# A change to a kernel

A Trainium2 kernel in raw Bass. Each change is traced through the code before it is run; then its result is given, and at the end why.

## The inputs

From the reference program:

~~~python
kernel_name = 'mk_early_fusion_d1_tok_img768_r4_2cabc1'
~~~

The reference program's inputs, by name, type and shape:

~~~text
x: float32 [8, 3, 96, 96]
txt: float32 [8, 512, 192]
L0_tok_W: float32 [192, 768]
L0_tok_b: float32 [192]
L0_attn_Wq: float32 [192, 192]
L0_attn_Wk: float32 [192, 192]
L0_attn_Wv: float32 [192, 192]
L0_attn_Wo: float32 [192, 192]
L0_attn_gammas: float32 [3]
L0_attn_gn_weight: float32 [192]
L0_attn_gn_bias: float32 [192]
L0_ffn_router_w: float32 [16, 192]
L0_ffn_w1: float32 [192, 3072]
L0_ffn_w2: float32 [3072, 192]
~~~

## The kernel

This version passes the check below. Parts that the changes do not touch are left out, as marked.

~~~python
from contextlib import ExitStack
import concourse.bass as bass
from concourse import mybir
F32 = mybir.dt.float32
F32R = mybir.dt.float32r
ALU = mybir.AluOpType
ACT = mybir.ActivationFunctionType
AX = mybir.AxisListType
P = 128
B = 8
D = 192
IMG = 36
TXT = 512
L = IMG + TXT
NT = -(-L // P)
LAST = L - (NT - 1) * P
HALF = L // 2
H = 3
HD = D // H
KT = 6
EPS = 1e-5
NEG = -3.0e38
SUMS = 64
KEY_LAST = SUMS + NT - 1
LX = (NT - 1) * P + KEY_LAST
WIDTH = [LX - I * P for I in range(NT)]
OFF = [sum(WIDTH[:I]) for I in range(NT)]
PW = sum(WIDTH)
E = 16
EW = [128] * 8 + [256] * 8
TILE_E = [e for e in range(E) for _ in range(EW[e] // P)]
NW = len(TILE_E)
LAST_OF = [max(k for k in range(NW) if TILE_E[k] == e) for e in range(E)]
TOPK = 8
W1_SHARE = NW * P // B
W2_PART = NW // 4
CREDIT = 1
QK_W, V_W, O_W, R_W = 512, 256, D, E
AW = QK_W + V_W + O_W + R_W
DECAY_L = 127 + L + 1
def rows(I):
    return P if I < NT - 1 else LAST
def nth(b, per, k):
    return b * per + k
def early_fusion(nc, patches, txt, tok_w, tok_b, gammas, gn_w, gn_b, attn_w, w1, w2, out):
    ctx = ExitStack()
    phase_a, staging = ExitStack(), ExitStack()
    def sb(name, shape, dt=F32, scope=ctx):
        return scope.enter_context(nc.sbuf_tensor(name, shape, dt))
    def sem(name):
        return ctx.enter_context(nc.semaphore(name))
    with ctx:
        h = sb("h", [P, B, NT, D])
        ident = sb("ident", [P, P])
        ps = ctx.enter_context(nc.psum_tensor("ps", [P, 8, 512], F32))
        psf = ps[:, :, :].rearrange("p b n -> p (b n)")
        def sg(name, shape, dt=F32):
            return sb(name, shape, dt, staging)
# ... lines 59 to 69 left out
        def sa(name, shape, dt=F32):
            return sb(name, shape, dt, phase_a)
        decay = sa("decay", [P, H, L])
        xn = sa("xn", [P, NT, 256])
# ... lines 74 to 88 left out
        ot = sa("ot", [P, 2, L])
        y01_hi, y01_lo, y2 = sa("y01_hi", [P, L], F32R), sa("y01_lo", [P, L], F32R), sa("y2", [P, L], F32R)
# ... lines 91 to 94 left out
        rstd = sa("rstd", [P, NT])
        st6b, mvb, vepsb, rstdb = sa("st6b", [P, NT, 6]), sa("mvb", [P, NT, 2]), sa("vepsb", [P, NT]), sa("rstdb", [P, NT])
        nmr, nmrb = sa("nmr", [P, NT]), sa("nmrb", [P, NT])
# ... lines 98 to 106 left out
        gscale, gshift, gtmp = sa("gscale", [P, 2]), sa("gshift", [P, 2]), sa("gtmp", [P, 2])
# ... lines 108 to 124 left out
        decay_rows = nc.dram_tensor("decay_rows", [H, P * DECAY_L], F32).ap()
        x2_dram = nc.dram_tensor("x2_dram", [B, P, 3 * L], F32).ap()
        comb_dram = nc.dram_tensor("comb_dram", [B, E, L], F32).ap()
# ... lines 128 to 133 left out
        ln1_var, ln1_rstd, ln1_normed, xn_ready = sem("ln1_var"), sem("ln1_rstd"), sem("ln1_normed"), sem("xn_ready")
# ... lines 135 to 137 left out
        v_done, v_copied = sem("v_done"), sem("v_copied")
        s_done, decayed, nm_ready = sem("s_done"), sem("decayed"), sem("nm_ready")
# ... lines 140 to 144 left out
        y_coeff, y_hi, y_lo = sem("y_coeff"), sem("y_hi"), sem("y_lo")
# ... lines 146 to 148 left out
        comb_ready, ct_done, ct_copied, ct_stored = sem("comb_ready"), sem("ct_done"), sem("ct_copied"), sem("ct_stored")
# ... lines 150 to 158 left out
        def apart(eng, name):
            eng.sem_inc(tick[name], 1)
        def iterations(eng, body):
            body(0, tail=False, router=False, more=True)
            body(1, tail=True, router=False, more=True)
            with eng.Fori(2, B - 1) as b:
                body(b, tail=True, router=True, more=True)
            body(B - 1, tail=True, router=True, more=False)
        def end_of_phase_a(eng):
            eng.drain().then_inc(phase, 1)
            eng.wait_ge(phase, 5)
        def tokens(ap, b, I):
            return ap[:rows(I), bass.ds(b, 1), I, :].rearrange("p a d -> p (a d)")
        @block.sync
        def _(sp):
            def load_h(b0, b1, s):
                src = txt[b0:b1]
                sp.dma_start(h[IMG:P, b0:b1, 0, :], src[:, 0:P - IMG, :].rearrange("b p d -> p b d")).then_inc(s, 16)
                for I in range(1, NT - 1):
                    lo = I * P - IMG
                    sp.dma_start(h[:, b0:b1, I, :], src[:, lo:lo + P, :].rearrange("b p d -> p b d")).then_inc(s, 16)
                sp.dma_start(h[0:LAST, b0:b1, NT - 1, :], src[:, TXT - LAST:TXT, :].rearrange("b p d -> p b d")).then_inc(s, 16)
# ... lines 181 to 197 left out
            def store_x2(u):
                sp.wait_ge(x2_lo, nth(u, 3, 3))
                sp.dma_start(x2_dram[bass.ds(u, 1), :, :].rearrange("a p n -> p (a n)"),
                             x2[:, :, :].rearrange("p c n -> p (c n)").bitcast(F32)).then_inc(x2_stored, 16)
            def store_ct(u):
                sp.wait_ge(ct_copied, CREDIT + nth(u, 1, 1))
                sp.dma_start(comb_dram[bass.ds(u, 1), :, :].rearrange("a e n -> e (a n)"),
                             ct[:, 0:L]).then_inc(ct_stored, 16)
            def load_x2(b):
                if b:
                    sp.wait_ge(ld_x2, 16 * b)
                sp.dma_start(x2_all[:, b, :, :].bitcast(F32), x2_dram[b].rearrange("p (c n) -> p c n", c=3)).then_inc(ld_x2, 16)
            def body(b, tail, router, more):
                sp.wait_ge(w1_split, nth(b, 1, 1))
                if more:
                    sp.dma_start(w1_raw, w1[:, :, bass.ds((b + 1) * W1_SHARE, W1_SHARE)]).then_inc(ld_w1, 16)
                else:
                    sp.dma_start(w2_first, w2[:, 0:W2_PART, :]).then_inc(ld_w2, 16)
                if router:
                    store_x2(b - 2)
                    store_ct(b - 2)
# ... lines 219 to 240 left out
            def gates(b, first, end=E):
                for e in range(first, end):
                    last = LAST_OF[(e - 4) % E] + 1
                    sp.wait_ge(gated, nth(b, NW, last) if e >= 4 else nth(b - 1, NW, last))
                    src = comb_dram[bass.ds(b, 1), e, :].rearrange("a n -> (a n)").partition_broadcast(P)
                    sp.dma_start(gate[e % 4][:, :, :].rearrange("p a n -> p (a n)"), src).then_inc(ld_gate[e % 4], 16)
            def store_out(b):
                sp.wait_ge(out_ready, nth(b, 2, 2))
                dst = out[bass.ds(b, 1), :, :].rearrange("a n d -> (a n) d")
                src = h[:, bass.ds(b, 1), :, :].rearrange("p a t d -> p (a t) d")
                sp.dma_start(dst[0:(NT - 1) * P, :].rearrange("(t p) d -> p t d", p=P), src[:, 0:NT - 1, :]).then_inc(out_stored, 16)
                sp.dma_start(dst[(NT - 1) * P:L, :], src[0:LAST, NT - 1, :]).then_inc(out_stored, 16)
# ... lines 253 to 262 left out
        def _(pool):
# ... lines 264 to 277 left out
            def rstd_of(b, var_sem, rs, m2, ve, nmean, ready):
                pool.wait_ge(var_sem, nth(b, 1, 1))
                pool.tensor_tensor(rs[:, :], ve[:, :], neg_half[:, :], ALU.pow)
                pool.tensor_tensor(nmean[:, :], zeros[:, :], m2[:, :, 0], ALU.subtract)
                pool.drain()
                pool.tensor_tensor(nmean[:, :], nmean[:, :], rs[:, :], ALU.mult).then_inc(ready, 1)
            def twice(b, normed, dst, ready):
                pool.wait_ge(normed, nth(b, 1, 1))
                apart(pool, "pool")
                pool.tensor_copy(dst[:, :, D:256], dst[:, :, P:D]).then_inc(ready, 1)
# ... lines 288 to 304 left out
            def gn_coefficients(t):
                pool.wait_ge(gn_var, nth(t, 1, 1))
                pool.tensor_tensor(grstd[:, :], gvar[:, :], neg_half[:, 0:2], ALU.pow)
                pool.drain()
                pool.tensor_tensor(gscale[:, :], grstd[:, :], gnw[:, :], ALU.mult)
                pool.drain()
                pool.tensor_tensor(gsub[:, :], gtot[:, :, 0], gscale[:, :], ALU.mult)
                pool.drain()
                pool.tensor_tensor(gshift[:, :], gnb[:, :], gsub[:, :], ALU.subtract).then_inc(y_coeff, 1)
            def second_norm(u):
                rstd_of(u, ln2_var, rstdb, mvb, vepsb, nmrb, ln2_rstd)
                twice(u, ln2_normed, xn2, xn2_ready)
            def body(b, tail, router, more):
                if router:
                    second_norm(b - 2)
                if more:
                    rstd_of(b + 1, ln1_var, rstd, mv, veps, nmr, ln1_rstd)
                halve_w1(b)
                if tail:
                    gn_coefficients(b - 1)
                if more:
                    twice(b + 1, ln1_normed, xn, xn_ready)
            iterations(pool, body)
            gn_coefficients(B - 1)
# ... lines 329 to 342 left out
        def _(sc_eng):
            a = sc_eng
            def copy(dst, src):
                return a.activation(dst, src, ACT.Copy)
            a.wait_ge(ld_aw, 16)
            copy(aw_hi[:, :, :], aw_raw[:, :, :]).then_inc(aw_hi_ready, 1)
            a.wait_ge(emb_done, 1)
            a.activation(emb[:, 0, :], ps[:, 0, 0:B * IMG], ACT.Identity, bias=tokb[:, 0:1])
            a.activation(emb[0:HD, 1, :], ps[0:HD, 1, 0:B * IMG], ACT.Identity, bias=tokb[0:HD, 1:2]).then_inc(emb_copied, 1)
            def norm_apply(b, rs, nmean, rs_ready, dst, normed):
                a.wait_ge(rs_ready, nth(b, 1, 1))
                for I in range(NT):
                    r = rows(I)
                    last = a.activation(dst[:r, I, 0:D], tokens(h, b, I), ACT.Identity, bias=nmean[:r, I:I + 1],
                                        scale=rs[:r, I:I + 1])
                last.then_inc(normed, 1)
            def x_hi(b):
                a.wait_ge(xt_ext, nth(b, 2, 1))
                copy(xa_hi[:, :], psf[:, 0:LX]).then_inc(xt_hi, 1)
                a.wait_ge(xt_ext, nth(b, 2, 2))
                copy(xb[:, :], psf[:, 1024:1024 + LX]).then_inc(xt_hi, 1)
            def halves(bank):
                return ps[:, bank:bank + 2, 0:HALF]
            def two(ap):
                return ap.rearrange("p (a n) -> p a n", a=2)
            def scale_probs(b):
                a.wait_ge(den_ready, nth(b, 1, 1))
                for I in range(2):
                    t = pr[0][:, OFF[I]:OFF[I] + WIDTH[I]]
                    last = a.activation(t, t, ACT.Copy, scale=inv_den[0][:, I:I + 1])
                last.then_inc(probs_scaled, 1)
            def qk_round(b, tiles):
                for i, (dst, bank) in enumerate(((q01_hi, 6), (k01_hi, 4), (q2, 0), (k2_hi, 2))):
                    if i not in tiles:
                        continue
                    a.wait_ge(qk_done, nth(b, 4, i + 1))
                    copy(two(dst[:, :]), halves(bank)).then_inc(qk_hi, 1)
            def v_copy(b, parts):
                for i, (bank, t0, n) in enumerate(((5, 0, 2), (4, 2, 2), (3, 4, 1))):
                    if i not in parts:
                        continue
                    r = P if n == 2 else KEY_LAST
                    a.wait_ge(v_done, nth(b, 3, i + 1))
                    src = ps[:r, bank, 0:256 * n].rearrange("p (t d) -> p t d", t=n)
                    copy(v[:r, t0:t0 + n, 0:HD], src[:, :, 0:HD])
                    copy(v[:r, t0:t0 + n, P + HD:3 * P], src[:, :, HD:256]).then_inc(v_copied, 1)
            def exps(b, hh, tiles=range(NT)):
                s = hh % 2
                if hh == 0 and not (isinstance(b, int) and b == 0):
                    a.wait_ge(pt_done, nth(b - 1, 4 * H, 4 * H))
                for I in tiles:
                    if I == 0:
                        a.wait_ge(nm_ready, nth(b, 2 * H, 2 * hh + 1))
                    elif I == 1:
                        a.wait_ge(nm_ready, nth(b, 2 * H, 2 * hh + 2))
                        a.activation(zero_score[s][:, :], nm[s][:, :], ACT.Exp)
                    r = rows(I)
                    cols = slice(OFF[I], OFF[I] + WIDTH[I])
                    last = a.activation(pr[s][:r, cols], sc[s][:r, cols], ACT.Exp, bias=nm[s][:r, I:I + 1],
                                        accum_out=row_sum[s][:r, I:I + 1])
                    if I == NT - 1:
                        last.then_inc(exp_done, 1)
            def pt_copy(b, hh, groups=(0, 1, 2, 3)):
                for g in groups:
                    a.wait_ge(pt_done, nth(b, 4 * H, 4 * hh + g + 1))
                    if g == 0:
                        last = copy(pt[:KEY_LAST, 0, :], ps[:KEY_LAST, 5, :])
                    elif g == 1:
                        copy(pt[:KEY_LAST, 1, 0:LAST], ps[:KEY_LAST, 4, 0:LAST])
                        last = copy(pt[:, 1, 64:64 + 3 * P], ps[:, 4, 64:64 + 3 * P])
                    elif g == 2:
                        last = copy(pt[:, 2, :], ps[:, 5, :])
                    else:
                        last = copy(pt[:, 3, 0:3 * P], ps[:, 4, 0:3 * P])
                    last.then_inc(pt_copied, 1)
            def o_copy(b, i):
                a.wait_ge(o_done, nth(b, 2, i + 1))
                if i == 0 and not (isinstance(b, int) and b == 0):
                    a.wait_ge(y_lo, nth(b - 1, 2, 1))
                tail = 64 * i
                copy(ot[:, i, 0:512], ps[:, 6, :])
                copy(ot[:, i, 512:L], ps[:, 7, tail:tail + LAST]).then_inc(o_copied, 1)
            def y_round(t, parts=(0, 1)):
                if 0 in parts:
                    a.wait_ge(y_coeff, nth(t, 1, 1))
                for i in parts:
                    dst = (y01_hi, y2)[i]
                    a.activation(dst[:, :], ot[:, i, :], ACT.Identity, bias=gshift[:, i:i + 1], scale=gscale[:, i:i + 1])
                    a.activation(ot[:, i, :], ot[:, i, :], ACT.Identity, bias=gshift[:, i:i + 1],
                                 scale=gscale[:, i:i + 1]).then_inc(y_hi, 1)
            def x2_round(t, bank):
                a.wait_ge(x2t_done, nth(t, 3, 1))
                a.wait_ge(x2_stored, CREDIT + 16 * t)
                copy(x2[:, 0, 512:L], ps[:, bank, X2_AT:X2_AT + LAST])
                copy(x2[:, 2, 512:L], ps[:, bank, X2_AT + 64:X2_AT + 64 + LAST]).then_inc(x2_hi, 1)
                a.wait_ge(x2t_done, nth(t, 3, 2))
                copy(x2[:, 0, 0:512], ps[:, 6, :]).then_inc(x2_hi, 1)
                a.wait_ge(x2t_done, nth(t, 3, 3))
                copy(x2[:, 2, 0:512], ps[:, 7, :]).then_inc(x2_hi, 1)
            def logits_copy(t):
                a.wait_ge(lg_done, nth(t, 1, 1))
                copy(lt[:, 0:L].rearrange("p (a n) -> p a n", a=2), ps[0:E, 6:8, 0:HALF]).then_inc(lt_copied, 1)
            def logits_exp(t):
                a.wait_ge(l_sub, nth(t, 1, 1))
                a.activation(lexp[:, :, :], lsub[:, :, :], ACT.Exp).then_inc(l_exp, 1)
            def comb_copy(t, bank):
                a.wait_ge(ct_done, nth(t, 1, 1))
                a.wait_ge(ct_stored, CREDIT + 16 * t)
                copy(ct[:, 0:512], ps[0:E, bank, :])
                copy(ct[:, 512:NT * P], ps[0:E, bank + 1, 0:P]).then_inc(ct_copied, 1)
            def body(b, tail, router, more):
                t, u = b - 1, b - 2
                qk_round(b, (0,))
                if tail:
                    scale_probs(t)
                qk_round(b, (1, 2, 3))
                if tail:
                    pt_copy(t, 2)
                if router:
                    norm_apply(u, rstdb, nmrb, ln2_rstd, xn2, ln2_normed)
                exps(b, 0, (0,))
                if tail:
                    o_copy(t, 1)
                exps(b, 0, (1, 2, 3, 4))
                if router:
                    x2_round(u, 1)
                exps(b, 1, (0,))
                v_copy(b, (0,))
                exps(b, 1, (1,))
                v_copy(b, (1,))
                exps(b, 1, (2,))
                v_copy(b, (2,))
                exps(b, 1, (3, 4))
                if router:
                    logits_copy(u)
                pt_copy(b, 0)
                if router:
                    logits_exp(u)
                if more:
                    norm_apply(b + 1, rstd, nmr, ln1_rstd, xn, ln1_normed)
                pt_copy(b, 1, (0, 1))
                if tail:
                    y_round(t, (0,))
                pt_copy(b, 1, (2, 3))
                if tail:
                    y_round(t, (1,))
                exps(b, 2, (0,))
                o_copy(b, 0)
                if not more:
                    exps(b, 2, (1, 2, 3, 4))
                if router:
                    comb_copy(u, 4 if more else 0)
                if more:
                    x_hi(b + 1)
                if more:
                    exps(b, 2, (1, 2, 3, 4))
            def drain(t, u):
                scale_probs(t)
                pt_copy(t, 2)
                o_copy(t, 1)
                y_round(t)
                norm_apply(u, rstdb, nmrb, ln2_rstd, xn2, ln2_normed)
                x2_round(u, 4)
                norm_apply(t, rstdb, nmrb, ln2_rstd, xn2, ln2_normed)
                logits_copy(u)
                logits_exp(u)
                x2_round(t, 4)
                logits_copy(t)
                comb_copy(u, 0)
                logits_exp(t)
                comb_copy(t, 4)
            for s in (x2_stored, ct_stored, ct_copied):
                a.sem_inc(s, CREDIT)
            norm_apply(0, rstd, nmr, ln1_rstd, xn, ln1_normed)
            x_hi(0)
            iterations(a, body)
            drain(B - 1, B - 2)
            end_of_phase_a(a)
            copy(w2_hi[:, 0:W2_PART, :], w2_first[:, :, 0:P])
            copy(w2_r[:, 0:W2_PART, :], w2_first[:, :, P:256]).then_inc(w2_hi_ready, 1)
            def gelu(b, k):
                a.wait_ge(up_done, nth(b, NW, k + 1))
                if k >= 3 or not isinstance(b, int) or b:
                    a.wait_ge(act_lo_ready, nth(b, NW, k - 2))
                a.activation(act[k % 3][:, :, :], ps[:, 2 * (k % 2):2 * (k % 2) + 2, 0:HALF],
                             ACT.Gelu_apprx_tanh).then_inc(gelu_done, 1)
            def act_round(b, k):
                a.wait_ge(gated, nth(b, NW, k + 1))
                if k >= 3 or not isinstance(b, int) or b:
                    a.wait_ge(down_done, nth(b, NW, k - 2))
                copy(act_hi[k % 3][:, :, :], act[k % 3][:, :, :]).then_inc(act_hi_ready, 1)
# ... lines 534 to 557 left out
        def _(dve):
# ... lines 559 to 573 left out
            dve.memset(mv[:, :, :], 1.0)
            dve.memset(xn[:, NT - 1, :], 0.0)
            dve.wait_ge(aw_hi_ready, 1)
            dve.tensor_tensor(aw_lo[:, :, :], aw_raw[:, :, :], aw_hi[:, :, :], ALU.subtract).then_inc(aw_lo_ready, 1)
            def norm_stats(b, s6, m2, ve, signal):
                norm_parts(b, s6)
                dve.drain()
                norm_join(s6, m2, ve, signal)
            def norm_parts(b, s6, tiles=range(NT)):
                for I in tiles:
                    dve.bn_stats(s6[:rows(I), I, :], tokens(h, b, I))
            def norm_join(s6, m2, ve, signal):
                for I in range(NT):
                    dve.bn_aggr(m2[:rows(I), I, :], s6[:rows(I), I, :])
                dve.drain()
                dve.tensor_scalar(ve[:, :], m2[:, :, 1], EPS, None, ALU.add).then_inc(signal, 1)
            def image_tokens(i):
                return dve.tensor_copy(h[0:IMG, 2 * i:2 * i + 2, 0, :],
                                       ps[0:IMG, 2 + i, 0:2 * D].rearrange("p (b d) -> p b d", b=2))
            dve.wait_ge(ld_h0, 16 * NT)
# ... lines 594 to 604 left out
            for I in range(NT):
                dve.memset(lower_count[:, I:I + 1], float((P - 1) * I))
            def score_padding():
                for t in (0, 1):
                    dve.memset(sc[t][:, :], NEG)
                dve.drain()
                for t in (0, 1):
                    for I in range(1, NT):
                        at = OFF[I] + WIDTH[I] - (NT - 1)
                        dve.memset(sc[t][:, at:at + I], 0.0)
            def sub(dst, src, hi):
                return dve.tensor_tensor(dst, src, hi, ALU.subtract)
            def halves(bank, p0=0):
                return ps[p0:P, bank:bank + 2, 0:HALF]
            def two(ap):
                return ap.rearrange("p (a n) -> p a n", a=2)
            def x_ext(b):
                for i, bank in enumerate((0, 2)):
                    dve.wait_ge(xt_done, nth(b, 2, i + 1))
                    dve.memset(ps[:, bank + 1, LAST:SUMS], 0.0)
                    dve.tensor_reduce(ps[:, bank + 1, SUMS:KEY_LAST],
                                      ps[:, bank, :].rearrange("p (t n) -> p t n", n=P), AX.X, ALU.add).then_inc(xt_ext, 1)
            def x_lo(b, chunks=(0, 1)):
                for c in chunks:
                    dve.wait_ge(xt_hi, nth(b, 2, c + 1))
                    if c == 0:
                        sub(xa_lo[:, :], psf[:, 0:LX], xa_hi[:, :]).then_inc(xt_lo, 1)
                    else:
                        sub(xb[HD:P, :], psf[HD:P, 1024:1024 + LX], xb[HD:P, :]).then_inc(xt_lo, 1)
            def qk_rest(b, tiles):
                for i, (dst, hi, bank) in enumerate(((q01_lo, q01_hi, 6), (k01_lo, k01_hi, 4), (q2, q2, 0), (k2_lo, k2_hi, 2))):
                    if i not in tiles:
                        continue
                    p0 = HD if dst is q2 else 0
                    dve.wait_ge(qk_hi, nth(b, 4, i + 1))
                    sub(two(dst[p0:P, :]), halves(bank, p0), two(hi[p0:P, :])).then_inc(qk_lo, 1)
            def apply_decay(b, hh):
                s = hh % 2
                for I in range(NT):
                    r, n = rows(I), L - P * I
                    if I <= 2:
                        dve.wait_ge(s_done, nth(b, 3 * H, 3 * hh + I + 1))
                        apart(dve, "dve")
                    dst, tab = sc[s][:r, OFF[I]:OFF[I] + n], decay[:r, hh, 0:n]
                    if I == 0:
                        dst, tab, src = two(dst), two(tab), ps[:, 0:2, 0:HALF]
                    elif I == 1:
                        src = ps[:, 2, 0:n]
                    else:
                        src = ps[:r, 3, S_AT[I]:S_AT[I] + n]
                    dve.tensor_tensor_reduce(out=dst, in0=src, in1=tab, scale=1.0 / 8, scalar=0.0 if I else NEG,
                                             op0=ALU.mult, op1=ALU.max,
                                             accum_out=mx[s][:r, I:I + 1]).then_inc(decayed, 1)
                    if I in (0, NT - 1):
                        dve.drain()
                        cols = slice(0, 1) if I == 0 else slice(1, NT)
                        dve.tensor_scalar(nm[s][:, cols], mx[s][:, cols], -1.0, None, ALU.mult).then_inc(nm_ready, 1)
            def normalise(b, hh):
                s = hh % 2
                dve.wait_ge(exp_done, nth(b, H, hh + 1))
                dve.tensor_tensor(den[s][:, :], zero_score[s][:, :], lower_count[:, :], ALU.mult)
                dve.drain()
                dve.tensor_tensor(den[s][:, :], den[s][:, :], row_sum[s][:, :], ALU.add)
                dve.drain()
                last = dve.reciprocal(inv_den[s][:, :], den[s][:, :])
                if hh == 2:
                    last.then_inc(den_ready, 1)
                dve.drain()
                for I in range(2 if hh == 2 else 0, NT):
                    t = pr[s][:rows(I), OFF[I]:OFF[I] + WIDTH[I]]
                    last = dve.tensor_scalar(t, t, inv_den[s][:rows(I), I:I + 1], None, ALU.mult)
                last.then_inc(probs_ready, 1)
            def gn_partial(t):
                dve.wait_ge(o_copied, nth(t, 2, 2))
                for i in range(2):
                    for j in range(2):
                        dve.bn_stats(gst[:, i, 6 * j:6 * j + 6], ot[:, i, j * HALF:(j + 1) * HALF])
                dve.drain()
                for i in range(2):
                    dve.bn_aggr(gmv[:, i, :], gst[:, i, :])
                dve.drain()
                dve.tensor_tensor(gtmp[:, :], gmv[:, :, 0], gmv[:, :, 0], ALU.mult)
                dve.drain()
                dve.tensor_tensor(gmv[:, :, 1], gmv[:, :, 1], gtmp[:, :], ALU.add).then_inc(gn_part, 1)
            def gn_variance(t):
                dve.wait_ge(gn_sum, nth(t, 1, 1))
                dve.tensor_copy(gtot[:, :, :], ps[:, 2, GN_AT:GN_AT + 4].rearrange("p (i k) -> p i k", i=2))
                dve.drain()
                dve.tensor_tensor(gtmp[:, :], gtot[:, :, 0], gtot[:, :, 0], ALU.mult)
                dve.drain()
                dve.tensor_tensor(gvar[:, :], gtot[:, :, 1], gtmp[:, :], ALU.subtract)
                dve.drain()
                dve.tensor_scalar(gvar[:, :], gvar[:, :], 0.0, EPS, ALU.max, ALU.add).then_inc(gn_var, 1)
            def y_rest(t):
                for i, (p0, lo, hi) in enumerate(((0, y01_lo, y01_hi), (HD, y2, y2))):
                    dve.wait_ge(y_hi, nth(t, 2, i + 1))
                    sub(lo[p0:P, :], ot[p0:P, i, :], hi[p0:P, :]).then_inc(y_lo, 1)
            def add_attention(t, banks, parts=(0, 1, 2)):
                for i in parts:
                    bank, t0, n = banks[i], 2 * i, (2, 2, 1)[i]
                    r = P if n == 2 else LAST
                    dve.wait_ge(wo_done, nth(t, 3, i + 1))
                    dst = h[:r, bass.ds(t, 1), t0:t0 + n, :].rearrange("p a t d -> p (a t) d")
                    src = ps[:r, bank, 0:256 * n].rearrange("p (t d) -> p t d", t=n)[:, :, 0:D]
                    dve.tensor_tensor(dst, src, dst, ALU.add).then_inc(wo_added, 1)
                dve.drain()
            def x2_rest(t, bank):
                for i in range(3):
                    dve.wait_ge(x2_hi, nth(t, 3, i + 1))
                    if i == 0:
                        sub(x2[:, 1, 512:L], ps[:, bank, X2_AT:X2_AT + LAST], x2[:, 0, 512:L])
                        last = sub(x2[HD:P, 2, 512:L], ps[HD:P, bank, X2_AT + 64:X2_AT + 64 + LAST], x2[HD:P, 2, 512:L])
                    elif i == 1:
                        last = sub(x2[:, 1, 0:512], ps[:, 6, :], x2[:, 0, 0:512])
                    else:
                        last = sub(x2[HD:P, 2, 0:512], ps[HD:P, 7, :], x2[HD:P, 2, 0:512])
                    last.then_inc(x2_lo, 1)
            def wide(ap, n):
                return ap.unsqueeze(2).broadcast_to([P, NT, n])
            def router_shift(t):
                dve.wait_ge(lgn_done, nth(t, 1, 1))
                logits = ps[:, 2, LG_AT:LG_AT + NT * E].rearrange("p (t e) -> p t e", t=NT)
                dve.tensor_reduce(lmax[:, :], logits, AX.X, ALU.max)
                dve.drain()
                dve.tensor_tensor(lsub[:, :, :], logits, wide(lmax[:, :], E), ALU.subtract).then_inc(l_sub, 1)
            def router_choose(t):
                dve.wait_ge(l_exp, nth(t, 1, 1))
                apart(dve, "dve")
                for I in range(NT):
                    dve.max(top[:, I, :], lexp[:, I, :])
                dve.drain()
                for I in range(NT):
                    dve.match_replace(left[:, I, :], top[:, I, :], lexp[:, I, :], -1.0)
                dve.tensor_reduce(tsum[:, :], top[:, :, :], AX.X, ALU.add)
                dve.drain()
                dve.reciprocal(tinv[:, :], tsum[:, :])
                dve.tensor_scalar(left[:, :, :], left[:, :, :], 0.0, None, ALU.is_lt)
                dve.drain()
                dve.tensor_tensor(chosen[:, :, :], left[:, :, :], lexp[:, :, :], ALU.mult)
                dve.drain()
                dve.tensor_tensor(comb[:, :, :], chosen[:, :, :], wide(tinv[:, :], E), ALU.mult).then_inc(comb_ready, 1)
            def body(b, tail, router, more):
                t, u = b - 1, b - 2
                if isinstance(b, int) and b == 0:
                    dve.wait_ge(ld_h, 16 * NT)
                qk_rest(b, (0,))
                if router:
                    norm_parts(u, st6b, (0, 1))
                qk_rest(b, (1,))
                if router:
                    norm_parts(u, st6b, (2, 3, 4))
                qk_rest(b, (2, 3))
                if router:
                    dve.drain()
                    norm_join(st6b, mvb, vepsb, ln2_var)
                if isinstance(b, int) and b == 0:
                    dve.wait_ge(ld_decay, 16)
                apply_decay(b, 0)
                if more:
                    norm_stats(b + 1, st6, mv, veps, ln1_var)
                apply_decay(b, 1)
                if router:
                    x2_rest(u, 1)
                normalise(b, 0)
                if tail:
                    gn_partial(t)
                normalise(b, 1)
                if tail:
                    gn_variance(t)
                if router:
                    router_shift(u)
                apply_decay(b, 2)
                if router:
                    router_choose(u)
                if tail:
                    y_rest(t)
                if more:
                    x_ext(b + 1)
                    if tail:
                        add_attention(t, (6, 7, 4), (0,))
                    x_lo(b + 1, (0,))
                    if tail:
                        add_attention(t, (6, 7, 4), (1,))
                    x_lo(b + 1, (1,))
                    if tail:
                        add_attention(t, (6, 7, 4), (2,))
                normalise(b, 2)
                if not more:
                    add_attention(t, (6, 7, 3))
            def drain(t, u):
                gn_partial(t)
                gn_variance(t)
                norm_stats(u, st6b, mvb, vepsb, ln2_var)
                y_rest(t)
                add_attention(t, (0, 1, 3))
                dve.wait_ge(ln2_rstd, nth(u, 1, 1))
                norm_stats(t, st6b, mvb, vepsb, ln2_var)
                x2_rest(u, 4)
                router_shift(u)
                x2_rest(t, 4)
                router_choose(u)
                router_shift(t)
                router_choose(t)
            x_ext(0)
            x_lo(0)
            score_padding()
            iterations(dve, body)
            drain(B - 1, B - 2)
            end_of_phase_a(dve)
            dve.wait_ge(w2_hi_ready, 1)
            sub(w2_lo[:, 0:W2_PART, :], w2_first[:, :, 0:P], w2_hi[:, 0:W2_PART, :])
            sub(w2_r[:, 0:W2_PART, HD:P], w2_first[:, :, P + HD:256], w2_r[:, 0:W2_PART, HD:P]).then_inc(w2_lo_ready, 1)
            def weigh(b, k):
                e = TILE_E[k]
                dve.wait_ge(gelu_done, nth(b, NW, k + 1))
                dve.wait_ge(ld_gate[e % 4], 16 * (b * (E // 4) + e // 4 + 1))
                dve.tensor_tensor(act[k % 3][:, :, :], act[k % 3][:, :, :], gate[e % 4][:, :, :],
                                  ALU.mult).then_inc(gated, 1)
            def act_rest(b, k):
                dve.wait_ge(act_hi_ready, nth(b, NW, k + 1))
                sub(act_lo[k % 3][:, :, :], act[k % 3][:, :, :], act_hi[k % 3][:, :, :]).then_inc(act_lo_ready, 1)
            def ffn(b, more):
                weigh(b, 2)
                for k in range(2, NW - 1):
                    weigh(b, k + 1)
                    act_rest(b, k)
                if more:
                    weigh(b + 1, 0)
                act_rest(b, NW - 1)
                if more:
# ... lines 835 to 865 left out
        def _(pe):
            def mm(dst, w, x, start, stop):
                return pe.matmul(dst, w, x, start=start, stop=stop)
            def series(dst, pairs):
                for i, (w, x) in enumerate(pairs):
                    last = mm(dst, w, x, i == 0, i == len(pairs) - 1)
                return last
            for k in range(KT):
                if k == 0:
# ... lines 875 to 888 left out
            def weights(c0, c1):
                return aw_hi[:, 0, c0:c1], aw_lo[:, 0, c0:c1], aw_hi[:, 1, c0:c1], aw_lo[:, 1, c0:c1]
            def x_transpose(b):
                pe.wait_ge(xn_ready, nth(b, 1, 1))
                if not isinstance(b, int) or b:
                    pe.wait_ge(decayed, nth(b - 1, NT * H, NT * H))
                for c in range(2):
                    for I in range(NT):
                        r = rows(I)
                        bank, at = (2 * c, I * P) if I < NT - 1 else (2 * c + 1, 0)
                        last = pe.transpose(ps[:, bank, at:at + r], xn[:r, I, c * P:(c + 1) * P], ident[:r, :r])
                    last.then_inc(xt_done, 1)
            def qk(b, tail, router):
# ... lines 902 to 916 left out
            def values(b, tail):
                ah, al, bh, bl = weights(QK_W, QK_W + V_W)
                for I in range(NT):
                    if I == 0:
                        if tail:
                            pe.wait_ge(pt_copied, nth(b - 1, 4 * H, 4 * H))
                        else:
                            pe.wait_ge(qk_lo, nth(b, 4, 2))
                    if I == NT - 1:
                        pe.wait_ge(decayed, nth(b, NT * H, 2 * NT))
                    r = P if I < NT - 1 else KEY_LAST
                    c = slice(I * P, I * P + r)
                    bank, at = (5 - I // 2, (I % 2) * 256) if I < NT - 1 else (3, 0)
                    last = series(ps[:r, bank, at:at + 256],
                                  [(xa_hi[:, c], ah), (xa_hi[:, c], al), (xa_lo[:, c], ah), (xb[:, c], bh), (xb[:, c], bl)])
                    if I in (1, 3, 4):
                        last.then_inc(v_done, 1)
            def scores(b, hh, tail, router):
# ... lines 935 to 940 left out
                for I in range(NT):
                    if hh == 0 and I < 2:
                        pe.wait_ge(qk_lo, nth(b, 4, 3 + I))
                    elif hh and I in (0, 1, 2):
                        k = (hh - 1) * NT + (1, 2, NT)[I]
                        pe.wait_ge(decayed, nth(b, NT * H, k))
                        if hh == 2 and I == 1 and router:
                            pe.wait_ge(l_sub, nth(b - 2, 1, 1))
                        if hh == 2 and I == 1 and tail:
                            pe.wait_ge(gn_var, nth(b - 1, 1, 1))
                        if hh == 2 and I == 2:
                            pe.wait_ge(v_copied, nth(b, 3, 3))
                    r, n = rows(I), L - P * I
                    q = slice(I * P, I * P + r)
# ... lines 955 to 958 left out
                    else:
                        parts = [(ps[:r, 3, S_AT[I]:S_AT[I] + n], I * P, L)]
                    for dst, m0, m1 in parts:
                        last = series(dst, [(a_[g, q], b_[g, m0:m1]) for a_, b_ in pairs])
                    if I in (0, 1, 4):
                        last.then_inc(s_done, 1)
            def gn_sums(t, head):
                if head:
                    pe.wait_ge(decayed, nth(t + 1, NT * H, NT + 2))
                pe.wait_ge(gn_part, nth(t, 1, 1))
                mm(ps[:, 2, GN_AT:GN_AT + 4], head_mean[:, :], gmv[:, :, :].rearrange("p i k -> p (i k)"), True, True).then_inc(gn_sum, 1)
            def project(t, last_free, banks):
                ah, al, bh, bl = weights(QK_W + V_W, QK_W + V_W + O_W)
                pe.wait_ge(y_lo, nth(t, 2, 2))
                for I in range(NT):
# ... lines 974 to 978 left out
                    last = series(ps[:r, bank, at:at + D],
                                  [(y01_hi[:, c], ah), (y01_hi[:, c], al), (y01_lo[:, c], ah), (y2[:, c], bh), (y2[:, c], bl)])
                    if I in (1, 3, 4):
                        last.then_inc(wo_done, 1)
            def probs_transpose(b, hh, groups=(0, 1, 2, 3)):
                s = hh % 2
                def tile(dst, I, J):
                    n = P if J < NT - 1 else KEY_LAST
                    r, at = rows(I), OFF[I] + (J - I) * P
                    return pe.transpose(dst, pr[s][:r, at:at + n], ident[:r, :r])
                for g in groups:
                    if g == 0:
                        pe.wait_ge(probs_ready, nth(b, H, hh + 1))
                        if hh == 2:
                            pe.wait_ge(probs_scaled, nth(b, 1, 1))
                        for I in range(NT - 1):
                            last = tile(ps[:KEY_LAST, 5, I * P:(I + 1) * P], I, NT - 1)
                    elif g == 1:
                        tile(ps[:KEY_LAST, 4, 0:LAST], NT - 1, NT - 1)
                        for I in range(3):
                            last = tile(ps[:, 4, 64 + I * P:64 + (I + 1) * P], I, 2)
                    elif g == 2:
                        pe.wait_ge(pt_copied, nth(b, 4 * H, 4 * hh + 1))
                        for I in range(4):
                            last = tile(ps[:, 5, I * P:(I + 1) * P], I, 3)
                    else:
                        pe.wait_ge(pt_copied, nth(b, 4 * H, 4 * hh + 2))
                        for I in range(2):
                            tile(ps[:, 4, I * P:(I + 1) * P], I, 1)
                        last = tile(ps[:, 4, 2 * P:3 * P], 0, 0)
                    last.then_inc(pt_done, 1)
            def attend(b, hh):
                first, last_head = hh != 1, hh != 0
                tail = 64 if hh == 2 else 0
                cols = slice(hh * P, (hh + 1) * P)
                pe.wait_ge(pt_copied, nth(b, 4 * H, 4 * hh + 2))
                mm(ps[:, 6, :], v[:KEY_LAST, 4, cols], pt[:KEY_LAST, 0, :], first, False)
                mm(ps[:, 7, tail:tail + LAST], v[:KEY_LAST, 4, cols], pt[:KEY_LAST, 1, 0:LAST], first, last_head)
                mm(ps[:, 6, 0:3 * P], v[:, 2, cols], pt[:, 1, 64:64 + 3 * P], False, False)
                pe.wait_ge(pt_copied, nth(b, 4 * H, 4 * hh + 3))
                mm(ps[:, 6, :], v[:, 3, cols], pt[:, 2, :], False, False)
                pe.wait_ge(pt_copied, nth(b, 4 * H, 4 * hh + 4))
                mm(ps[:, 6, 0:2 * P], v[:, 1, cols], pt[:, 3, 0:2 * P], False, False)
                last = mm(ps[:, 6, 0:P], v[:, 0, cols], pt[:, 3, 2 * P:3 * P], False, last_head)
                if last_head:
                    last.then_inc(o_done, 1)
            def x2_transpose(u, bank1):
                pe.wait_ge(xn2_ready, nth(u, 1, 1))
                apart(pe, "pe")
                for c in range(2):
                    last = pe.transpose(ps[:, bank1, X2_AT + 64 * c:X2_AT + 64 * c + LAST], xn2[:LAST, NT - 1, c * P:(c + 1) * P], ident[:LAST, :LAST])
                last.then_inc(x2t_done, 1)
                for c, bank in ((0, 6), (1, 7)):
                    for I in range(NT - 1):
                        last = pe.transpose(ps[:, bank, I * P:(I + 1) * P], xn2[:, I, c * P:(c + 1) * P], ident[:, :])
                    last.then_inc(x2t_done, 1)
            def logits(u):
                ah, al, bh, bl = weights(QK_W + V_W + O_W, AW)
                pe.wait_ge(x2_lo, nth(u, 3, 3))
                for n, bank in ((0, 6), (1, 7)):
                    c = slice(n * HALF, (n + 1) * HALF)
                    last = series(ps[0:E, bank, 0:HALF],
                                  [(ah, x2[:, 0, c]), (al, x2[:, 0, c]), (ah, x2[:, 1, c]), (bh, x2[:, 2, c]), (bl, x2[:, 2, c])])
                last.then_inc(lg_done, 1)
            def logits_transpose(u, head):
                pe.wait_ge(lt_copied, nth(u, 1, 1))
                if head:
                    pe.wait_ge(decayed, nth(u + 2, NT * H, NT + 2))
                apart(pe, "pe")
                for I in range(NT):
                    at = LG_AT + I * E
                    last = pe.transpose(ps[:, 2, at:at + E], lt[:, I * P:(I + 1) * P], ident[0:E, 0:E])
                last.then_inc(lgn_done, 1)
            def comb_transpose(u, first):
                pe.wait_ge(comb_ready, nth(u, 1, 1))
                for I in range(NT):
                    bank, at = (first, I * P) if I < NT - 1 else (first + 1, 0)
                    last = pe.transpose(ps[0:E, bank, at:at + P], comb[:, I, :], ident[:, :])
                last.then_inc(ct_done, 1)
            def body(b, tail, router, more):
                t, u = b - 1, b - 2
                qk(b, tail, router)
                if tail:
                    pe.wait_ge(qk_lo, nth(b, 4, 2))
                    probs_transpose(t, 2, (0, 1))
                scores(b, 0, tail, router)
                if tail:
                    probs_transpose(t, 2, (2, 3))
                    pe.wait_ge(qk_lo, nth(b, 4, 1))
                    attend(t, 2)
                scores(b, 1, tail, router)
                if router:
                    pe.wait_ge(o_copied, nth(t, 2, 2))
                    pe.wait_ge(decayed, nth(b, NT * H, NT + 1))
                    x2_transpose(u, 1)
                values(b, tail)
                if router:
                    logits(u)
                pe.wait_ge(v_copied, nth(b, 3, 3))
                probs_transpose(b, 0, (0, 1))
                if router:
                    logits_transpose(u, True)
                if tail:
                    gn_sums(t, True)
                probs_transpose(b, 0, (2, 3))
                if tail and not router:
                    pe.wait_ge(o_copied, nth(t, 2, 2))
                attend(b, 0)
                pe.wait_ge(pt_copied, nth(b, 4 * H, 4))
                probs_transpose(b, 1, (0, 1))
                scores(b, 2, tail, router)
                probs_transpose(b, 1, (2, 3))
                attend(b, 1)
                if more:
                    x_transpose(b + 1)
                if router:
                    comb_transpose(u, 4 if more else 0)
                if tail and more:
                    pe.wait_ge(o_copied, nth(b, 2, 1))
                    project(t, (ct_copied, CREDIT + nth(u, 1, 1)) if router else None, (6, 7, 4))
            def drain(t, u):
                pe.wait_ge(o_copied, nth(t, 2, 1))
                project(u, None, (6, 7, 3))
                probs_transpose(t, 2)
                pe.wait_ge(wo_added, nth(u, 3, 3))
                attend(t, 2)
                gn_sums(t, False)
                pe.wait_ge(ct_copied, CREDIT + nth(u - 1, 1, 1))
                project(t, None, (0, 1, 3))
                pe.wait_ge(o_copied, nth(t, 2, 2))
                x2_transpose(u, 4)
                logits(u)
                pe.wait_ge(gn_var, nth(t, 1, 1))
                logits_transpose(u, False)
                x2_transpose(t, 4)
                logits(t)
                pe.wait_ge(wo_added, nth(t, 3, 3))
                comb_transpose(u, 0)
                pe.wait_ge(l_sub, nth(u, 1, 1))
                logits_transpose(t, False)
                comb_transpose(t, 4)
# ... lines 1120 to 1123 left out
            pe.wait_ge(w1_split, B)
            def up(b, k, parts=(0, 1)):
                if k == 0 and 0 in parts:
                    pe.wait_ge(ld_x2, 16 * (b + 1))
                if k >= 2 or not isinstance(b, int) or b:
                    pe.wait_ge(gelu_done, nth(b, NW, k - 1))
                w = slice(k * P, (k + 1) * P)
                for n in parts:
                    def x(c):
                        return x2_all[:, bass.ds(b, 1), c, n * HALF:(n + 1) * HALF].rearrange("p a n -> p (a n)")
                    last = series(ps[:, 2 * (k % 2) + n, 0:HALF],
                                  [(w1_hi[:, 0, w], x(0)), (w1_lo[:, 0, w], x(0)), (w1_hi[:, 0, w], x(1)),
                                   (w1_hi[:, 1, w], x(2)), (w1_lo[:, 1, w], x(2))])
                if 1 in parts:
                    last.then_inc(up_done, 1)
            def down(b, k):
# ... lines 1140 to 1145 left out
                hi, lo = act_hi[k % 3], act_lo[k % 3]
                if k == 0 and (not isinstance(b, int) or b):
                    pe.wait_ge(out_ready, nth(b - 1, 2, 1))
                for n in range(2):
                    mm(ps[:, 4 + n, 0:HALF], w2_hi[:, k, :], hi[:, n, :], first, False)
                    mm(ps[:, 4 + n, 0:HALF], w2_lo[:, k, :], hi[:, n, :], False, False)
                    mm(ps[:, 4 + n, 0:HALF], w2_hi[:, k, :], lo[:, n, :], False, last_k)
                if k == 0 and (not isinstance(b, int) or b):
                    pe.wait_ge(out_ready, nth(b - 1, 2, 2))
                for n in range(2):
# ... lines 1156 to 1184 left out
LG_AT = L - P
GN_AT = LG_AT + NT * E
X2_AT = 320
S_AT = {2: 0, 3: L - 2 * P, 4: (L - 2 * P) + (L - 3 * P)}
def _stack(np, wt):
    return np.ascontiguousarray(np.stack([wt[0:128], np.concatenate([wt[128:192], wt[128:192]])], axis=1))
def kernel(x, txt, L0_tok_W, L0_tok_b, L0_attn_Wq, L0_attn_Wk, L0_attn_Wv, L0_attn_Wo, L0_attn_gammas,
           L0_attn_gn_weight, L0_attn_gn_bias, L0_ffn_router_w, L0_ffn_w1, L0_ffn_w2):
# ... lines 1193 to 1201 left out
    def columns(vec):
        return np.stack([vec[0:128], np.concatenate([vec[128:192], vec[128:192]])], axis=1)
    arrays = {
        "patches": img.transpose(1, 0, 2),
# ... lines 1206 to 1217 left out
    args = [nc.dram_tensor(n, a.shape, F32, kind="ExternalInput").ap() for n, a in arrays.items()]
    out = nc.dram_tensor("out", (B, L, D), F32, kind="ExternalOutput").ap()
# ... lines 1220 to 1223 left out
~~~

## The check

Each version is built for the chip and then run in the instruction-level simulator with its race detector on. The run must end, and the outputs must be finite and agree with the reference within bounds. A version can fail by a data race, a semaphore race, a deadlock, NaN or inf, wrong values, a read of memory that it has not written, or a refusal by the build. The simulator fills memory that was never written with NaN and refuses most reads of bytes that still belong to an earlier tile.

## Change 1, to the kernel above

~~~diff
--- before.py
+++ after.py
@@ -422,14 +422,14 @@
                 tail = 64 * i
                 copy(ot[:, i, 0:512], ps[:, 6, :])
                 copy(ot[:, i, 512:L], ps[:, 7, tail:tail + LAST]).then_inc(o_copied, 1)
-            def y_round(t, parts=(0, 1)):
-                if 0 in parts:
+            def y_of(dst, i):
+                return a.activation(dst, ot[:, i, :], ACT.Identity, bias=gshift[:, i:i + 1], scale=gscale[:, i:i + 1])
+            def y_round(t, i):
+                if i == 0:
                     a.wait_ge(y_coeff, nth(t, 1, 1))
-                for i in parts:
-                    dst = (y01_hi, y2)[i]
-                    a.activation(dst[:, :], ot[:, i, :], ACT.Identity, bias=gshift[:, i:i + 1], scale=gscale[:, i:i + 1])
-                    a.activation(ot[:, i, :], ot[:, i, :], ACT.Identity, bias=gshift[:, i:i + 1],
-                                 scale=gscale[:, i:i + 1]).then_inc(y_hi, 1)
+                y_of((y01_hi, y2)[i][:, :], i)
+            def y_whole(t, i):
+                y_of(ot[:, i, :], i).then_inc(y_hi, 1)
             def x2_round(t, bank):
                 a.wait_ge(x2t_done, nth(t, 3, 1))
                 a.wait_ge(x2_stored, CREDIT + 16 * t)
@@ -472,20 +472,24 @@
                 v_copy(b, (1,))
                 exps(b, 1, (2,))
                 v_copy(b, (2,))
+                pt_copy(b, 0, (0, 1))
                 exps(b, 1, (3, 4))
                 if router:
                     logits_copy(u)
-                pt_copy(b, 0)
+                pt_copy(b, 0, (2, 3))
+                if more:
+                    norm_apply(b + 1, rstd, nmr, ln1_rstd, xn, ln1_normed)
                 if router:
                     logits_exp(u)
-                if more:
-                    norm_apply(b + 1, rstd, nmr, ln1_rstd, xn, ln1_normed)
+                if tail:
+                    y_round(t, 0)
                 pt_copy(b, 1, (0, 1))
                 if tail:
-                    y_round(t, (0,))
+                    y_whole(t, 0)
+                    y_round(t, 1)
                 pt_copy(b, 1, (2, 3))
                 if tail:
-                    y_round(t, (1,))
+                    y_whole(t, 1)
                 exps(b, 2, (0,))
                 o_copy(b, 0)
                 if not more:
@@ -500,7 +504,9 @@
                 scale_probs(t)
                 pt_copy(t, 2)
                 o_copy(t, 1)
-                y_round(t)
+                for i in range(2):
+                    y_round(t, i)
+                    y_whole(t, i)
                 norm_apply(u, rstdb, nmrb, ln2_rstd, xn2, ln2_normed)
                 x2_round(u, 4)
                 norm_apply(t, rstdb, nmrb, ln2_rstd, xn2, ln2_normed)
@@ -763,9 +769,9 @@
                 if more:
                     norm_stats(b + 1, st6, mv, veps, ln1_var)
                 apply_decay(b, 1)
+                normalise(b, 0)
                 if router:
                     x2_rest(u, 1)
-                normalise(b, 0)
                 if tail:
                     gn_partial(t)
                 normalise(b, 1)
@@ -773,9 +779,8 @@
                     gn_variance(t)
                 if router:
                     router_shift(u)
+                    router_choose(u)
                 apply_decay(b, 2)
-                if router:
-                    router_choose(u)
                 if tail:
                     y_rest(t)
                 if more:
@@ -805,9 +810,9 @@
                 router_choose(u)
                 router_shift(t)
                 router_choose(t)
+            score_padding()
             x_ext(0)
             x_lo(0)
-            score_padding()
             iterations(dve, body)
             drain(B - 1, B - 2)
             end_of_phase_a(dve)
@@ -1072,15 +1077,16 @@
                     pe.wait_ge(decayed, nth(b, NT * H, NT + 1))
                     x2_transpose(u, 1)
                 values(b, tail)
+                pe.wait_ge(v_copied, nth(b, 3, 2))
+                probs_transpose(b, 0, (0, 1))
                 if router:
                     logits(u)
-                pe.wait_ge(v_copied, nth(b, 3, 3))
-                probs_transpose(b, 0, (0, 1))
+                probs_transpose(b, 0, (2, 3))
                 if router:
                     logits_transpose(u, True)
                 if tail:
                     gn_sums(t, True)
-                probs_transpose(b, 0, (2, 3))
+                pe.wait_ge(v_copied, nth(b, 3, 3))
                 if tail and not router:
                     pe.wait_ge(o_copied, nth(t, 2, 2))
                 attend(b, 0)
~~~

### Trace

1. The hunks in order.
 - ACT: `y_round(t, parts)` splits into `y_round(t, i)` (rounded `y01_hi` or `y2`, waits `y_coeff`) and `y_whole(t, i)` (`ot[:, i]` in place, increments `y_hi`), through `y_of`.
 - ACT `body`: `pt_copy(b, 0, (0, 1))` moves ahead of `exps(b, 1, (3, 4))`, `norm_apply(b + 1)` ahead of `logits_exp(u)`, and `y_round(t, 0)` ahead of `pt_copy(b, 1, (0, 1))`.
 - ACT `drain`: a loop over the two halves.
 - DVE `body`: `normalise(b, 0)` precedes `x2_rest(u, 1)`, and `router_choose(u)` precedes `apply_decay(b, 2)`.
 - DVE preamble: `score_padding()` precedes `x_ext(0)`.
 - PE `body`: `probs_transpose(b, 0, (0, 1))` waits for `v_copied` 3b+2 and precedes `logits(u)`; groups (2, 3) follow `logits(u)`; the 3b+3 wait now guards only `attend(b, 0)`.

2. The y split. Does `y_hi` still count two per sample, each after both writes? In `body`, `y_whole(t, 0)` gives 2t+1 and `y_whole(t, 1)` gives 2t+2. Each follows the matching `y_round` on ACT, whose queue the Trainium skill calls strict FIFO. `y_rest` waits `nth(t, 2, i + 1)`, so it sees both `ot[:, i]` and the rounded tile. The rounded tile is computed from `ot[:, i]` before the in-place write, so both use the same affine. `y_round(t, 1)` carries no wait, but `y_coeff` was already met in `y_round(t, 0)`. The new helper has the same operands as the old calls.

3. `y01_hi` is now written earlier. Can `project(t-1)` still be reading it? `y_coeff` for t comes from Pool after `gn_var`, which comes from DVE after `gn_sum`, which PE increments in body b. `project(t-1)` ended PE's body b-1, and matmuls complete in program order. DVE's `y_rest(t-1)` also precedes `gn_variance(t)`. The chain covers `y2` as well. `gn_partial(t)` reads `ot` before that same chain, so the in-place write is ordered too.

4. Next sample's coefficients: Pool overwrites `gscale` only after `gn_var` for t+1, which needs `o_copied(b, 2)`. ACT issues that in its next body, after both `y_whole` calls. Ordered.

5. Does the earlier `y_coeff` wait close a cycle? For b=3, t=2, u=1, ACT has by then passed `exps(3, 1)`, `logits_copy(1)`, `pt_copy(3, 0)`, `norm_apply(4)` and `logits_exp(1)`.
 - `y_coeff` needs `gn_variance(2)`, after `normalise(3, 1)`, which needs `exp_done`: already issued.
 - `gn_sum` needs PE past `logits(1)`, `probs_transpose(3, 0, (2, 3))` and `logits_transpose(1)`, whose waits are `x2_lo`, `pt_copied` 1 and 2 of this head, `lt_copied` and `decayed` 52: all issued earlier by ACT or DVE.
 - Pool reaches `gn_coefficients(2)` after `rstd_of(4)` and `halve_w1(3)`. The latter is left out, but its position is unchanged.
 Nothing in the chain needs `pt_copy(3, 1)`.

6. The earlier `pt_copy(b, 0, (0, 1))` needs `pt_done` 12b+2. PE issues those after `values(b)` and `v_copied` 3b+2. ACT issues the three `v_copy` parts earlier, so PE is fed. `values` at I=4 waits for `decayed` 15b+10, all of `apply_decay(b, 1)`, which precedes `normalise(b, 0)` on DVE. That normalise needs `exp_done` for head 0, already issued, and no longer waits behind `x2_rest`. This holds for b=0, where only these parts exist, and for b=7.

7. Is `v_copied` 3b+2 enough for the transposes' banks? `v_copy` maps i=0 to bank 5, i=1 to bank 4, i=2 to bank 3. Group 0 writes bank 5 and group 1 writes bank 4. The second increment sits on the second copy out of bank 4, after both copies out of bank 5. Bank 3 may still be read by ACT, but PE writes only banks 4 and 5, then 6 and 7 in `logits`. Groups 2 and 3 wait for `pt_copied` 12b+1 and 12b+2 before reusing banks 5 and 4. `attend(b, 0)`, which reads `v[:KEY_LAST, 4]`, still waits for 3b+3. That closes the bank question and the read of `v`.

8. Banks 6 and 7: `logits(u)` waits `x2_lo` 3u+3, past DVE's reads and, through `x2_hi`, ACT's. `attend(b, 0)` comes after `logits_transpose`, which waits `lt_copied`, so `logits_copy` has read. In body 1 the `o_copied(t, 2)` wait is kept ahead of `attend`.

9. Bank 1: `x2_rest` now reads it later. `scores(b, 2)` rewrites banks 0 and 1, yet it follows `logits(u)` on PE, which waited for `x2_lo`. No conflict arises.

10. `exps(b, 2)` overwrites `pr[0]`. All four `pt_copy(b, 0, …)` groups still precede it on ACT, so `pt_done` 12b+4 was observed. `pt` slots 0 and 1 were last read by `attend(t, 2)`, before `pt_done` of body b on PE.

11. `router_choose(u)` before `apply_decay(b, 2)`: can it wait for ever? It needs `l_exp`, hence `l_sub` from the preceding `router_shift`, and ACT must clear `pt_copy(b, 0, (2, 3))` and `norm_apply(b+1)`. The latter needs `ln1_rstd`; DVE ran `norm_stats(b+1)` before `apply_decay(b, 1)`, and Pool's `second_norm(u)` ahead of it needs `ln2_var` and ACT's early `norm_apply(u)`. All are upstream. PE may sit at `probs_transpose(b, 1, (2, 3))` meanwhile, harmlessly.

12. Buffers of that move: `comb` was last read by `comb_transpose(u-1)` at the end of PE's body b-1. The new write follows `lgn_done` for u, a later PE instruction. `lexp` is rewritten only after `l_sub` for u, behind `router_choose(u-1)` on DVE. Bank 2 is rewritten by `scores(b, 2)` at I=1 after `l_sub` and `gn_var`. The drains inside `router_choose` travel with it.

13. `normalise(b, 0)` next to `apply_decay(b, 1)`: it touches `den[0]`, `inv_den[0]` and `pr[0]`; the predecessor wrote `nm[1]`. The following `x2_rest` writes `x2` only. No read-after-write without a drain appears.

14. `score_padding()` earlier: could `sc` overlay staging memory in use? Allocation lines are left out. However, the sibling `xn`, allocated in `phase_a` near the front, is memset with no wait of its own, before the aw load is awaited; an overlay reaching past it to `sc` would already collide there. Within DVE, the NEG memset is drained before the zeros. `at` starts at OFF+576-128I, beyond the scores' end OFF+548-128I, so `apply_decay` is disjoint from the zeros. ACT reads after `nm_ready`, which follows a drain. The question is settled as far as printed lines go.

15. `drain` on ACT: i=0 waits `y_coeff`, then writes and increments; i=1 writes and increments without a wait. This is the old sequence. No semaphore gains a second writer.

16. Weighing: no fault was found. The riskiest new access is PE's write of banks 5 and 4 with only two `v_copy` parts done; `pe.wait_ge(v_copied, nth(b, 3, 2))` together with the order 5, 4, 3 closes it. The residual doubt is the hidden staging layout under `sc`. The forecast is a pass.

Verdict before the run: it passes the check (chance of passing: 88 in 100).

### Result

The version failed with a data race.

~~~text
PsumBankConflict: PSUM bank conflict (core 0): PE WRITE(ps) and the earlier DVE READ(ps) both use PSUM bank 0, partitions 0-31, and nothing orders them: the earlier instruction is DVE instruction #983 and engine PE is only synchronized with DVE instructions through #982.
Prior Instruction I-2524 : DVE TENSOR_TENSOR_REDUCE_MULT_MAX out=[dt.float32@sc0_set:[[1620, 128], [1, 548]], dt.float32@mx0_set:[[5, 128], [1, 1]]] in=[dt.float32@ps_set:[[4096, 128], [512, 2], [1, 274]], dt.float32@decay_set+1096:[[1644, 128], [1, 548]], -300000000000000000000000000000000000000, 0.125] isa_opcode=174 verify=True op_name=TENSOR_TENSOR_REDUCE_MULT_MAX rd1_en=True subdim=0 shape=CustomDveShape.TTSS imm2=0.0 row=1 perf_max=0 stateful=False 
Current Instruction I-4339 :  PE Matmult wait:S[comb_ready]>=6 out=[dt.float32@ps_set:[[4096, 16], [1, 128]]] in=[dt.float32@ident_set:[[128, 128], [1, 128]], dt.float32@comb_set:[[80, 128], [1, 16]]] start_tensor_calc=True stop_tensor_calc=True is_transpose=True tile_size=(128, 32) tile_position=(0, 0) 
~~~

## Trying a fix

PE's transpose of `comb` into bank 0 (`comb_ready` >= 6, so u=5, b=7) is unordered with DVE #983; PE knows DVE only through #982. The decay offset 1096 = 2*548 marks #983 as tile 0 of `apply_decay(7, 2)`, which reads banks 0 and 1. In body 7 `x_transpose`, with its full `decayed` wait, is skipped, and `comb_transpose(u, 4 if more else 0)` takes banks 0 and 1. Its `comb_ready` wait used to follow `apply_decay(b, 2)`. Moving `router_choose(u)` ahead of that line removed the cover. PE needs tile 0's `decayed` count, 15b+11; later tiles read banks 2 and 3. A wait in PE's last body keeps the moved DVE line. Earlier router bodies use banks 4 and 5, and the drain's bank 3 write follows `y_lo`.

~~~diff
--- before.py
+++ after.py
@@ -1099,4 +1099,6 @@
                     x_transpose(b + 1)
                 if router:
+                    if not more:
+                        pe.wait_ge(decayed, nth(b, NT * H, 2 * NT + 1))
                     comb_transpose(u, 4 if more else 0)
                 if tail and more:
~~~

For b=7 the wait asks for 116, the increment attached to the reported DVE read, so both banks that `comb_transpose(5, 0)` writes are released. It cannot close a cycle: that read needs only `scores(7, 2)`, earlier on PE, and DVE work that is already fed. The counts stay as they were, since no increment is added. The remaining risk is another order once implied by the late `router_choose` that shows only in the drain; none was found in the printed lines. Chance of passing: 90 in 100.

The patched version passed the check.

The run confirms the cause, and the patched version passed the check, though it was not run on a chip. The patch cures the fault: the wait orders the PE write after tile 0's read in the last sample and keeps the whole change. It gives up only the unsafe overlap of that transpose with the read.

## Why change 1 failed

A wait on a semaphore covers only the work queued before the increment that it counts, and what that queue had itself waited for by then. The rule comes from the two queues in the printed code: DVE signals `comb_ready` at the end of `router_choose(u)`, and PE's transposes of `comb` wait for nothing else. Before the change the head-2 reads stood earlier on DVE, so the signal also covered them. PE's own `decayed` waits in `scores(b, 2)` stop at head 1, 7·15+10 = 115.

A chip is exposed too: the PSUM skill page makes simultaneous access to one bank and quadrant an error with wrong data, and an early PE write would destroy the scores. Whether the timing meets it is not run.

The trace in hindsight. The gap is in step 12: what it says of the buffers holds, but it is not enough. It examined the `router_choose` move through "`comb`", "`lexp`" and "Bank 2", but not what `comb_ready` had been protecting at its waiter. It never followed `comb_transpose(u, 4 if more else 0)` to its banks when `more` is false. Step 9 looked at banks 0 and 1 only for `x2_rest`, and step 11 asked only whether `router_choose(u)` on DVE could wait for ever.

The printed code shows it: `pe.wait_ge(comb_ready, nth(u, 1, 1))` is the sole wait in `comb_transpose`, and `src = ps[:, 0:2, 0:HALF]` is the DVE read.

Step 14 inferred the layout of `sc` from `xn`, which is not a proof; the patched version passed with `score_padding()` in its new place. Step 16 named the writes of banks 5 and 4 as the riskiest access and forecast a pass; both are wrong, because the access that failed is the write of bank 0 that step 12 left out.

To carry over. When a block that signals a semaphore is moved ahead of other work on its queue, list every waiter on that semaphore and what the old position let it assume, including in the last iteration, where a neighbouring wait and the PSUM banks differ.
